# A change to a kernel

A Trainium2 kernel in raw Bass. Each change is traced through the code before it is run; then its result is given, and at the end why.

## The inputs

From the reference program:

~~~python
kernel_name = 'mk_gnn_preln_d2_gnn_r8_460af6'
~~~

The reference program's inputs, by name, type and shape:

~~~text
x: float32 [1250, 512]
src: int32 [21250]
dst: int32 [21250]
node_vec1: float32 [1250, 1]
L0_gnn_f_w1: float32 [64, 16]
L0_gnn_f_b1: float32 [16]
L0_gnn_f_w2: float32 [16, 16]
L0_gnn_f_b2: float32 [16]
L0_gnn_s1_w: float32 [4, 16, 512]
L0_gnn_s1_b: float32 [4, 512]
L0_gnn_b1_w: float32 [4, 16, 512]
L0_gnn_b1_b: float32 [4, 512]
L0_gnn_wq: float32 [4, 512, 512]
L0_gnn_bq: float32 [4, 512]
L0_gnn_wk: float32 [4, 512, 512]
L0_gnn_bk: float32 [4, 512]
L0_gnn_wv: float32 [4, 512, 512]
L0_gnn_bv: float32 [4, 512]
L0_gnn_wo: float32 [4, 512, 512]
L0_gnn_bo: float32 [4, 512]
L0_gnn_s2_w: float32 [4, 16, 512]
L0_gnn_s2_b: float32 [4, 512]
L0_gnn_b2_w: float32 [4, 16, 512]
L0_gnn_b2_b: float32 [4, 512]
L0_gnn_m_w1: float32 [4, 512, 512]
L0_gnn_m_b1: float32 [4, 512]
L0_gnn_m_w2: float32 [4, 512, 512]
L0_gnn_m_b2: float32 [4, 512]
L1_gnn_W1: float32 [512, 512]
L1_gnn_b1: float32 [512]
L1_gnn_W2: float32 [512, 512]
L1_gnn_b2: float32 [512]
~~~

## The kernel

This version passes the check below. Parts that the changes do not touch are left out, as marked.

~~~python
from contextlib import ExitStack
import concourse.bass as bass
from concourse import mybir
ALU = mybir.AluOpType
ACT = mybir.ActivationFunctionType
F32 = mybir.dt.float32
F32R = mybir.dt.float32r
F16 = mybir.dt.float16
BF16 = mybir.dt.bfloat16
I32 = mybir.dt.int32
AX_X = mybir.AxisListType.X
N = 1250
D = 512
E = 21250
L = 4
H = 4
# ... lines 17 to 19 left out
T = 125
NT = N // T
W = 2 * T
NC = NT // 2
KD = D // 128
# ... lines 25 to 28 left out
UNITS = 2 * H
EPS = 1e-5
SCALE = DH ** -0.5
BIG = 1e38
FLOOR = 1e30
MAGIC = 1.5 * 2.0 ** 23
# ... lines 35 to 41 stand in the diff
    counts_dram = nc.dram_tensor("counts_scratch", [N, N], F32, kind="Internal").ap()
    q_dram = nc.dram_tensor("q_scratch", [NC, 128, KD * W], F32, kind="Internal").ap()
    bias_dram = nc.dram_tensor("edge_bias_scratch", [N, N], F32, kind="Internal").ap()
    with ExitStack() as ctx:
        at = [(nc.sbuf_base + 31) // 32 * 32]
        def place(name, shape, dt, where):
            return nc.alloc_sbuf_tensor_at(name, shape, dt, offset=where)
        def region(nbytes):
            start = at[0]
            at[0] += (nbytes + 31) // 32 * 32
            assert at[0] <= nc.sbuf_usable_end, at[0]
            return start
        def sb(name, shape, dt=F32):
            n = 1
            for k in shape[1:]:
                n *= k
            return place(name, shape, dt, region(n * (2 if dt in (F16, BF16) else 4)))
        def sem(name):
            return ctx.enter_context(nc.semaphore(name))
        z = sb("z", [T, NT, D])
        r_kv = region(2 * 4 * KD * N + 2 * 4 * NT * D)
        kT = place("kT", [128, 2, KD, N], F32R, r_kv)
        V = place("V", [T, 2, NT, D], F32R, r_kv + 2 * 4 * KD * N)
        pbuf = sb("pbuf", [T, 2 * N])
# ... lines 66 to 89 stand in the diff
        ident = sb("ident", [128, 128])
        cols = sb("cols", [128, 3 * L * KD + KD])
        eps = sb("eps", [T, 1])
        stats = sb("stats", [T, 2, 6])
        mv = sb("mv", [T, 2, 2])
        lnv = sb("lnv", [T, 2])
        r0 = sb("r0", [T, 2])
        nt_a = sb("nt_a", [T, 2])
        nt_b = sb("nt_b", [T, 2])
        nt_c = sb("nt_c", [T, 2])
        rstd = sb("rstd", [T, 2])
        ztmp = sb("ztmp", [T, 2, D])
        nmx = sb("nmx", [T, 2])
        den = sb("den", [T, 2])
        dmx = sb("dmx", [T, 2])
        rden = sb("rden", [T, 2])
# ... lines 106 to 110 left out
        def packer(start, end):
            cur = [start]
            def pack(name, shape, dt=F32):
# ... lines 114 to 119 left out
                return place(name, shape, dt, here)
            return pack
        kv_end = r_kv + 2 * 4 * (KD * N + NT * D)
        late = packer(r_kv, kv_end)
        counts = late("counts", [T, NT, N])
# ... lines 125 to 131 stand in the diff
        early = packer(r_kv, kv_end)
        early2 = packer(r_bt, r_bt + 2 * 4 * N)
        embT = early2("embT", [2 * NFREQ, N])
        h1T = early("h1T", [C, N])
        oh_src = early("oh_src", [T, QUAD, N], BF16)
        oh_dst = early("oh_dst", [T, QUAD, T + 1], BF16)
        iota16 = early("iota16", [T, N], F16)
        iota_i = early("iota_i", [T, N], I32)
        zeros16 = early("zeros16", [T, D], BF16)
# ... lines 141 to 143 left out
        nb = early("nb", [2 * NFREQ, N])
        ph = early("ph", [2 * NFREQ, N])
# ... lines 146 to 151 left out
        ct = pbuf[:, 0:N]
# ... lines 153 to 168 left out
        ps = ctx.enter_context(nc.psum_tensor("ps", [128, 8, 512], F32))
        psf = ps[:, :, :].rearrange("p b n -> p (b n)")
        ps_S = psf[0:T, 0:N]
        ps_sb = ps[0:T, 0:4, :].rearrange("p (u a) n -> p u a n", u=2)
        ps_T = ps[:, 3:6, :]
        ps_yT = ps[:, 4:6, :]
        ps_q = ps[:, 6:8, :]
        s = {}
        for name in ("x_ld edge_ld small_ld brow_ld ident consts edge_f edge_t edgeT brow_t cols emb_u emb_r emb_f emb emb_h "
                     "h1 cond_mm condT rm rel cand cand_t red red_t tab prefix tabi onehot oh_used ct_mm ct ct_deg ct_t ct_e "
# ... lines 179 to 185 stand in the diff
        block = ctx.enter_context(nc.Block())
        def rows(ap2):
            return ((0, LOW_ROWS), (LOW_ROWS, T))
        def settled(eng):
            eng.sem_inc(s["settled"], 1)
        @block.sync
        def _(sp):
# ... lines 193 to 196 left out
            sp.dma_start(nb[:, :], node_vec1.rearrange("n a -> a n").to_broadcast([2 * NFREQ, N])).then_inc(s["small_ld"], 16)
# ... lines 198 to 201 left out
            for i, b in enumerate((bq, bk, m_b1)):
                sp.dma_start(brow[i * L * KD:(i + 1) * L * KD, :], b.rearrange("l (k p) -> (l k) p", p=128)).then_inc(s["brow_ld"], 16)
            sp.dma_start(brow[3 * L * KD:3 * L * KD + KD, :], g_b1.rearrange("(k p) -> k p", p=128)).then_inc(s["brow_ld"], 16)
            for t in range(NT):
                sp.dma_start(z[:, t, :], x[t * T:(t + 1) * T, :]).then_inc(s["x_ld"], 16)
            def load_w(slot, w, name):
                sp.dma_start(slot, w.rearrange("(k p) n -> p k n", p=128)).then_inc(s[name], 16)
            def lay(w, l):
# ... lines 210 to 219 stand in the diff
                    sp.dma_start(lnw[q:q + C, 0, :], lay(sw, l)).then_inc(s["ldLN"], 16)
                    sp.dma_start(lnw[q + C:q + C + 1, 0, :], row(sbias, l)).then_inc(s["ldLN"], 16)
                    sp.dma_start(lnw[q:q + C, 1, :], lay(bw, l)).then_inc(s["ldLN"], 16)
                    sp.dma_start(lnw[q + C:q + C + 1, 1, :], row(bbias, l)).then_inc(s["ldLN"], 16)
            def load_o(l):
# ... lines 225 to 232 stand in the diff
                    start = g * W + u * T + a
                    view = bias_dram[bass.ds(start, b - a), :] if not isinstance(g, int) else bias_dram[start:start + b - a, :]
                    sp.dma_start(bt[a:b, u, :], view).then_inc(s[f"st{u}"], 16)
# ... lines 236 to 244 stand in the diff
            with sp.Fori(0, NT) as t:
                sp.wait_ge(s["bdone"], t + 1)
# ... lines 247 to 258 stand in the diff
                sp.wait_ge(s["lnS"], 2 * l + 1)
                settled(sp)
                load_ln(l, s2_w, s2_b, b2_w, b2_b)
                with sp.Fori(0, NC - 1) as g:
                    G = l * NC + g
                    sp.wait_ge(s["qg"], AHEAD + H * (G + 1))
                    sp.dma_start(qc_flat, q_view(g + 1)).then_inc(s["q_ld"], 16)
                    for u in range(2):
                        sp.wait_ge(s["ttr"], AHEAD + (UNITS * G + UNITS - 1 + u))
                        load_bias(g + 1, u)
                sp.wait_ge(s["lnS"], 2 * l + 2)
# ... lines 270 to 289 stand in the diff
                    load_o(l + 1)
# ... lines 291 to 296 stand in the diff
            for c in range(NC):
                if c:
                    sp.wait_ge(s["g_xz"], c)
# ... lines 300 to 306 left out
        def _(pool):
            g = nc.gpsimd
            for name in AHEAD_OF:
# ... lines 310 to 314 left out
            g.iota(iota_i[:, :], pattern=[[1, N]], base=0, channel_multiplier=0).then_inc(s["consts"], 1)
# ... lines 316 to 336 left out
            g.memset(lnw[:, :, :], 0.0).then_inc(s["consts"], 1)
            pool.wait_ge(s["consts"], 12)
            g.memset(condS[:, :].bitcast(F32), 0.0).then_inc(s["consts"], 1)
# ... lines 340 to 345 stand in the diff
                g.tensor_scalar(blk_max[:, :, :], cblk[:, :, :], 1.0, None, ALU.max).then_inc(s["bmax"], 1)
                pool.wait_ge(s["bst_out"], AHEAD + t * 16)
                settled(pool)
# ... lines 349 to 352 left out
            def split_ln(i):
                pool.wait_ge(s["ldLN"], 192 * (i + 1))
                pool.wait_ge(s["sb"], AHEAD + NC * i)
                settled(pool)
                g.tensor_copy(lnS[:, :, :], lnw[:, :, :]).then_inc(s["lnhi"], 1)
                pool.wait_ge(s["lnhi"], i + 1)
                settled(pool)
                q = slice(32, 32 + C + 1)
                g.tensor_tensor(lnS[q, :, :], lnw[q, :, :], lnS[q, :, :].bitcast(F32), ALU.subtract).then_inc(s["lnS"], 1)
                pool.wait_ge(s["lnS"], i + 1)
                settled(pool)
            def cond_chunk(f, c):
                pool.wait_ge(s["sb"], AHEAD + f)
                settled(pool)
                g.tensor_copy(condc[:, :], condS[:, bass.ds(c * W, W)].bitcast(F32)).then_inc(s["condc"], 1)
            def q_head(G, h):
                pool.wait_ge(s["q_ld"], 16 * (G + 1))
                settled(pool)
                g.tensor_copy(qg[:, 0, h, :], qc[:, h, :]).then_inc(s["qgh"], 1)
                pool.wait_ge(s["qgh"], H * G + h + 1)
                settled(pool)
                g.tensor_tensor(qg[:, 1, h, :], qc[:, h, :], qg[:, 0, h, :].bitcast(F32), ALU.subtract).then_inc(s["qg"], 1)
# ... lines 375 to 381 stand in the diff
                    g.tensor_copy(vh, ztmp[:, u, :]).then_inc(s["vhi"], 1)
                    pool.wait_ge(s["vhi"], i + 1)
                    g.tensor_tensor(vl, ztmp[:, u, :], vh.bitcast(F32), ALU.subtract).then_inc(s["v_e"], 1)
            pool.wait_ge(s["condS"], 1)
            with pool.Fori(0, L) as l:
                split_ln(2 * l)
                cond_chunk(2 * NC * l, 0)
                with pool.Fori(0, NC - 1) as c:
# ... lines 390 to 395 stand in the diff
                    G = l * NC + g_
                    for h in range(H):
# ... lines 398 to 405 stand in the diff
        def _(act):
            sc = nc.scalar
            act.wait_ge(s["consts"], 14)
            act.wait_ge(s["emb_f"], 1)
            sc.activation(embT[:, :], phr[:, :], ACT.Sin, scale=6.2831850).then_inc(s["emb"], 1)
            act.wait_ge(s["emb_h"], 3)
            act.wait_ge(s["small_ld"], 16 * 5)
            sc.activation(h1T[:, :], psf[0:C, 0:N], ACT.Silu, bias=fb[:, 0:1]).then_inc(s["h1"], 1)
            sc.preload_act_table_set("natural_log_exp_and_others")
            for i, (a, b) in enumerate(COLS):
                act.wait_ge(s["cond_mm"], 3)
                sc.activation(condT[0:C, a:b], psf[0:C, 2048 + a:2048 + b], ACT.Identity, bias=fb[:, 1:2]).then_inc(s["condT"], 1)
            with act.Fori(0, NT) as t:
                act.wait_ge(s["ct_mm"], t + 1)
                act.wait_ge(s["ct_t"], AHEAD + 3 * t)
                act.wait_ge(s["ct_deg"], AHEAD + t)
                sc.activation(ct, ps_S, ACT.Copy).then_inc(s["ct"], 1)
                act.wait_ge(s["cnt_out"], AHEAD + 16 * t)
                for p, (a, b) in enumerate(PIECES):
                    act.wait_ge(s["ct_t"], AHEAD + (t * 3 + p + 1))
                    sc.activation(cblk[:, a:b, :], ps_T[0:T, p, 0:(b - a) * T].rearrange("p (t n) -> p t n", n=T),
                                  ACT.Copy).then_inc(s["ct_e"], 1)
                act.wait_ge(s["bmax"], t + 1)
                sc.activation(blk_ln[:, :, :], blk_max[:, :, :], ACT.Ln).then_inc(s["bln"], 1)
            def rsqrt0(f):
                act.wait_ge(s["stats"], f + 1)
                sc.activation(lnv[:, :], mv[:, :, 1], ACT.Ln, bias=eps[:, :]).then_inc(s["lnv"], 1)
                act.wait_ge(s["lnv"], f + 1)
# ... lines 434 to 457 stand in the diff
                    sc.activation(P[:, u, :], P[:, u, :], ACT.Exp, bias=nmx[:, u:u + 1], scale=-1.0,
                                  accum_out=den[:, u:u + 1]).then_inc(s["exp"], 1)
            def turn_out(U, h, u):
                for i, (a, b) in enumerate(PIECES):
                    act.wait_ge(s["Tp"], AHEAD + 3 * U + i + 1)
                    sc.activation(PT[:, h % 2, 0, a:b, u * T:(u + 1) * T],
                                  ps_T[0:T, i, 0:(b - a) * T].rearrange("p (t n) -> p t n", n=T), ACT.Copy).then_inc(s["Thi"], 1)
            def attn_out(G, h):
                act.wait_ge(s["PV"], H * G + h + 1)
                sc.activation(outTg[:, h, :], ps_q[:, h % 2, 0:W], ACT.Copy).then_inc(s["oT"], 1)
            def attn_group(G, last):
                for k in range(UNITS):
                    h, u = k // 2, k % 2
                    turn_out(UNITS * G + k, h, u)
# ... lines 472 to 478 left out
            F0 = NC
            with act.Fori(0, L) as l:
                f = 2 * NC * l
                rsqrt0(F0 + f)
                with act.Fori(0, NC - 1) as c:
                    yT_out(f + c)
                    rsqrt0(F0 + f + c + 1)
# ... lines 486 to 490 left out
                exp_unit(UNITS * NC * l, 0)
                exp_unit(UNITS * NC * l + 1, 1)
                with act.Fori(0, NC - 1) as g_:
                    attn_group(l * NC + g_, False)
# ... lines 495 to 500 stand in the diff
                    h_out(l, c)
                yT_out(f2 + NC - 1)
                h_out(l, NC - 1)
            fg = 2 * NC * L
            act.wait_ge(s["g_dg"], 1)
            sc.activation(dis_a[:, :], dis_b[:, :], ACT.Ln).then_inc(s["g_dg"], 1)
            act.wait_ge(s["g_dg"], 2)
            sc.activation(dis0[:, :], dis_a[:, :], ACT.Exp, scale=-0.5).then_inc(s["g_dg"], 1)
            for c in range(NC):
                rsqrt0(F0 + fg + c)
                yT_out(fg + c)
            for j in range(KD):
                act.wait_ge(s["g_agd"], j + 1)
                sc.activation(aggT[:, j, :], aggT[:, j, :], ACT.Relu,
                              bias=cols[:, 3 * L * KD + j:3 * L * KD + j + 1]).then_inc(s["g_agT"], 1)
        @block.vector
        def _(dve):
# ... lines 518 to 532 left out
            v.tensor_tensor(phr[:, :], ph[:, :], phr[:, :], ALU.subtract).then_inc(s["emb_f"], 1)
# ... lines 534 to 559 left out
            v.tensor_copy(cols[:, L * KD:], ps[:, 6, L * KD:3 * L * KD + KD]).then_inc(s["cols"], 1)
# ... lines 561 to 587 left out
            v.tensor_tensor(condS[64:64 + C + 1, :], condT[:, :], condS[0:C + 1, :].bitcast(F32), ALU.subtract).then_inc(s["condS"], 1)
            with dve.Fori(0, NT) as t:
# ... lines 590 to 601 left out
                dve.wait_ge(s["ct"], AHEAD + (t + 1))
                v.tensor_reduce(deg[:, bass.ds(t, 1)], ct, AX_X, ALU.add).then_inc(s["ct_deg"], 1)
# ... lines 604 to 615 left out
            def front_norm(f, c):
                dve.wait_ge(s["r0"], f + 1)
                dve.wait_ge(s["stats"], f + 1)
                v.scalar_tensor_tensor(out=nt_a[:, :], in0=mv[:, :, 1], scalar=EPS, in1=r0[:, :], op0=ALU.add,
                                       op1=ALU.mult).then_inc(s["nw"], 1)
                dve.wait_ge(s["nw"], 4 * f + 1)
                v.tensor_tensor(nt_b[:, :], nt_a[:, :], r0[:, :], ALU.mult).then_inc(s["nw"], 1)
                dve.wait_ge(s["nw"], 4 * f + 2)
                v.tensor_scalar(nt_c[:, :], nt_b[:, :], -0.5, 1.5, ALU.mult, ALU.add).then_inc(s["nw"], 1)
                dve.wait_ge(s["nw"], 4 * f + 3)
                v.tensor_tensor(rstd[:, :], nt_c[:, :], r0[:, :], ALU.mult).then_inc(s["nw"], 1)
                dve.wait_ge(s["nw"], 4 * f + 4)
                for u in range(2):
                    e = v.tensor_scalar(xn[:, u, :], tile_of(c, u), mv[:, u, 0:1], rstd[:, u:u + 1], ALU.subtract, ALU.mult)
                e.then_inc(s["xn"], 1)
            def front_mod(f):
                dve.wait_ge(s["sb"], AHEAD + f + 1)
                dve.wait_ge(s["xn"], F0 + f + 1)
                dve.wait_ge(s["yTp"], AHEAD + f)
# ... lines 635 to 642 left out
            F0 = NC
            dve.wait_ge(s["x_ld"], 16 * NT)
            dve.wait_ge(s["ct_t"], AHEAD + 3 * NT)
            for c in range(NC):
                front_stats(c, c)
# ... lines 648 to 656 stand in the diff
                                           op1=ALU.subtract).then_inc(s["k_e"], 1)
            def v_out(l, c):
                dve.wait_ge(s["ldA"], 64 * (l + 1))
                dve.wait_ge(s["v_mm"], l * NC + c + 1)
                dve.wait_ge(s["v_e"], AHEAD + 2 * (l * NC + c))
                for u in range(2):
                    v.tensor_tensor(ztmp[:, u, :], ps_q[0:T, u, :], bvb[:, :], ALU.add).then_inc(s["vt"], 1)
            def score_max(G, U, u, first):
                dve.wait_ge(s["S"], U + 1)
                dve.wait_ge(s[f"st{u}"], 32 * (G + 1))
                if not first:
                    dve.wait_ge(s["Tp"], AHEAD + (3 * (U - 1)))
                settled(dve)
                v.tensor_tensor_reduce(out=P[:, u, :], in0=ps_S, in1=bt[:, u, :], scale=-1.0, scalar=FLOOR,
                                       op0=ALU.add, op1=ALU.min, accum_out=nmx[:, u:u + 1]).then_inc(s["ttr"], 1)
            def normalise(U, u):
                dve.wait_ge(s["exp"], U + 1)
                v.tensor_scalar(dmx[:, u:u + 1], den[:, u:u + 1], 1e-30, None, ALU.max).then_inc(s["dmx"], 1)
                dve.wait_ge(s["dmx"], U + 1)
                v.reciprocal(rden[:, u:u + 1], dmx[:, u:u + 1]).then_inc(s["rden"], 1)
                dve.wait_ge(s["rden"], U + 1)
                v.tensor_scalar(P[:, u, :], P[:, u, :], rden[:, u:u + 1], None, ALU.mult).then_inc(s["P"], 1)
            def turn_low(U, h, u):
                for i, (a, b) in enumerate(PIECES):
                    dve.wait_ge(s["Thi"], 3 * U + i + 1)
                    o = PT[:, h % 2, :, a:b, u * T:(u + 1) * T]
                    v.tensor_tensor(o[:, 1], ps_T[0:T, i, 0:(b - a) * T].rearrange("p (t n) -> p t n", n=T),
                                    o[:, 0].bitcast(F32), ALU.subtract).then_inc(s["Te"], 1)
            def attn_add(l, g_):
                dve.wait_ge(s["ldO"], 32 * (l + 1))
                G = l * NC + g_
                for u in range(2):
                    dve.wait_ge(s["wo_mm"], 2 * G + u + 1)
                    v.tensor_tensor(ztmp[:, u, :], ps_q[0:T, u, :], bob[:, :], ALU.add).then_inc(s["zt"], 1)
                for u in range(2):
                    dve.wait_ge(s["zt"], 2 * G + u + 1)
                    v.tensor_tensor(tile_of(g_, u), tile_of(g_, u), ztmp[:, u, :], ALU.add).then_inc(s["zB"], 1)
            def mlp_add(l, c):
                dve.wait_ge(s["ldM"], 48 * (l + 1))
                a = l * NC + c
                for u in range(2):
                    dve.wait_ge(s["o_mm"], 2 * a + u + 1)
                    v.tensor_tensor(ztmp[:, u, :], ps_q[0:T, u, :], b2b[:, :], ALU.add).then_inc(s["zct"], 1)
                for u in range(2):
                    dve.wait_ge(s["zct"], 2 * a + u + 1)
                    v.tensor_tensor(tile_of(c, u), tile_of(c, u), ztmp[:, u, :], ALU.add).then_inc(s["zC"], 1)
            def attn_chunk(l, g_, last):
                G = l * NC + g_
                for k in range(UNITS):
                    n = k + 2
                    if n < UNITS or not last:
                        score_max(G + n // UNITS, UNITS * G + n, n % 2, False)
                    turn_low(UNITS * G + k, k // 2, k % 2)
                    if n < UNITS or not last:
                        normalise(UNITS * G + n, n % 2)
                attn_add(l, g_)
            dve.wait_ge(s["z0"], NC)
            with dve.Fori(0, L) as l:
                f = 2 * NC * l
                dve.wait_ge(s["zC"], AHEAD + f)
                front_stats(F0 + f, 0)
# ... lines 718 to 728 stand in the diff
                    score_max(l * NC, UNITS * NC * l + u, u, True)
                    normalise(UNITS * NC * l + u, u)
                with dve.Fori(0, NC - 1) as g_:
                    attn_chunk(l, g_, False)
                attn_chunk(l, NC - 1, True)
                dve.wait_ge(s["zB"], AHEAD + f + 2 * NC)
                dve.wait_ge(s["Tp"], AHEAD + 3 * UNITS * NC * (l + 1))
                f2 = 2 * NC * l + NC
# ... lines 737 to 747 stand in the diff
            v.tensor_tensor(dis_a[:, :], dis_b[:, :], dis0[:, :], ALU.mult).then_inc(s["g_dg"], 1)
            dve.wait_ge(s["g_dg"], 4)
            v.tensor_tensor(dis_a[:, :], dis_a[:, :], dis0[:, :], ALU.mult).then_inc(s["g_dg"], 1)
            dve.wait_ge(s["g_dg"], 5)
            v.tensor_scalar(dis_b[:, :], dis_a[:, :], -0.5, 1.5, ALU.mult, ALU.add).then_inc(s["g_dg"], 1)
# ... lines 753 to 758 stand in the diff
            dve.wait_ge(s["g_cnt"], 16 * NT)
            for t in range(NT):
                e = v.tensor_tensor(counts[:, t, t * T:(t + 1) * T], counts[:, t, t * T:(t + 1) * T], ident[0:T, 0:T], ALU.add)
            e.then_inc(s["g_A"], 1)
            fg = 2 * NC * L
            dve.wait_ge(s["zC"], AHEAD + fg)
            for c in range(NC):
                dve.wait_ge(s["g_x"], 32 * (c + 1))
                v.tensor_tensor(z[:, 2 * c:2 * c + 2, :], z[:, 2 * c:2 * c + 2, :], xs[:, :, :], ALU.add).then_inc(s["g_xz"], 1)
                dve.wait_ge(s["g_xz"], c + 1)
                front_stats(F0 + fg + c, c)
                front_norm(F0 + fg + c, c)
# ... lines 771 to 776 stand in the diff
                                    ALU.mult).then_inc(s["g_hs"], 1)
            dve.wait_ge(s["g_bc"], 1)
            v.tensor_copy(disb[:, :], psf[:, 0:N]).then_inc(s["g_disb"], 1)
            dve.wait_ge(s["g_disb"], 1)
            for j in range(KD):
                dve.wait_ge(s["g_ag"], j + 1)
                o = 1536 * (j % 2)
                v.tensor_tensor(aggT[:, j, :], psf[:, o:o + N], disb[:, :], ALU.mult).then_inc(s["g_agd"], 1)
            for t in range(NT):
                dve.wait_ge(s["g_hs_mm"], NT + t + 1)
                v.tensor_scalar(hs[:, t, :], ps_q[0:T, t % 2, :], dis[:, t:t + 1], None, ALU.mult).then_inc(s["g_hs"], 1)
# ... lines 788 to 794 left out
        def _(pe):
            mm = nc.tensor.matmul
# ... lines 797 to 814 left out
            for a, b in COLS:
                mm(psf[0:C, a:b], fw1[:, :], embT[:, a:b], start=True, stop=True).then_inc(s["emb_h"], 1)
            pe.wait_ge(s["h1"], 1)
            pe.wait_ge(s["cols"], 1)
            pe.wait_ge(s["tabi"], 1)
            pe.wait_ge(s["edgeT"], 1)
            for a, b in COLS:
                mm(psf[0:C, 2048 + a:2048 + b], fw2[:, :], h1T[:, a:b], start=True, stop=True).then_inc(s["cond_mm"], 1)
            pe.wait_ge(s["consts"], 14)
            pe.wait_ge(s["condT"], 3)
            mm(ps[0:T, 7, :], zeros16[:, 0:T], zeros16[:, :], start=True, stop=True).then_inc(s["oh_used"], QUAD)
            with pe.Fori(0, NT) as t:
                quads = pe.value_load(tab[0:1, bass.ds(t + NT, 1)], min_val=1, max_val=EC // QUAD + 1)
                before = pe.value_load(tab[0:1, bass.ds(t + 2 * NT, 1)], min_val=0, max_val=(EC // QUAD + 1) * NT)
                pe.wait_ge(s["ct"], AHEAD + t)
# ... lines 830 to 842 left out
                pe.wait_ge(s["ct"], AHEAD + t + 1)
                pe.wait_ge(s["ct_e"], AHEAD + 3 * t)
                for p, (a, b) in enumerate(PIECES):
                    for m in range(a, b):
                        e = turn(ps_T[0:T, p, (m - a) * T:(m - a + 1) * T], ct[:, m * T:(m + 1) * T], ident[0:T, 0:T])
                    e.then_inc(s["ct_t"], 1)
            def product(out_, lhs, rhs, start, stop):
                for i, (a, b) in enumerate(((0, 0), (0, 1), (1, 0))):
                    e = mm(out_, lhs(a), rhs(b), start=start and i == 0, stop=stop and i == 2)
                return e
            def scale_bias(f, i):
# ... lines 854 to 856 left out
                for u in range(2):
                    for a in range(2):
                        e = mm(ps_sb[:, u, a, :], condc[:, u * T:(u + 1) * T], lnS[:, a, :], start=True, stop=True)
                e.then_inc(s["sb"], 1)
            def turn_y(f, k_e=None):
                pe.wait_ge(s["y"], AHEAD + f + 1)
                pe.wait_ge(s["yT"], AHEAD + f)
                if k_e is not None:
                    pe.wait_ge(s["k_e"], AHEAD + k_e)
                for k in range(KD):
                    for u in range(2):
# ... lines 868 to 909 stand in the diff
                pe.wait_ge(s["qg"], AHEAD + (H * G + h + 1))
                pe.wait_ge(s["ttr"], AHEAD + U)
                for a, b in COLS:
                    e = product(psf[0:T, a:b], lambda i: qg[:, i, h, u * T:(u + 1) * T], lambda i: kT[:, i, h, a:b], True, True)
                e.then_inc(s["S"], 1)
            def turn_probs(U, u):
                pe.wait_ge(s["P"], U + 1)
                pe.wait_ge(s["Te"], AHEAD + 3 * U)
                for p, (a, b) in enumerate(PIECES):
                    for m in range(a, b):
                        e = turn(ps_T[0:T, p, (m - a) * T:(m - a + 1) * T], P[:, u, m * T:(m + 1) * T], ident[0:T, 0:T])
                    e.then_inc(s["Tp"], 1)
            def attend(G, h, part):
                ms = (range(0, NT // 2), range(NT // 2, NT), range(NT))[part]
                if part != 1:
                    pe.wait_ge(s["Te"], AHEAD + 3 * UNITS * G + 3 * (2 * h + 2))
                    if h < 2:
                        pe.wait_ge(s["zB"], AHEAD + 2 * G)
                    else:
                        pe.wait_ge(s["oT"], H * G + h - 1)
                for m in ms:
                    e = product(ps_q[:, h % 2, 0:W], lambda i: V[:, i, m, h * DH:(h + 1) * DH], lambda i: PT[:, h % 2, i, m, :],
                                m == 0, m == NT - 1)
                if part != 0:
                    e.then_inc(s["PV"], 1)
            def attn_group(l, g_, last):
                G = l * NC + g_
                for k in range(UNITS):
                    n = k + 2
                    if n < UNITS or not last:
                        scores(G + n // UNITS, UNITS * G + n, n % UNITS // 2, n % 2)
                    turn_probs(UNITS * G + k, k % 2)
                    if k >= 2:
                        attend(G, k // 2 - 1, k % 2)
                attend(G, H - 1, 2)
# ... lines 945 to 951 stand in the diff
                pe.wait_ge(s["zC"], AHEAD + 2 * NC * l)
                settled(pe)
                turn_y(2 * NC * l)
                with pe.Fori(0, NC - 1) as c:
                    project(l, c, True)
                project(l, NC - 1, False)
                pe.wait_ge(s["k_e"], AHEAD + KD * NC * (l + 1))
                pe.wait_ge(s["v_e"], AHEAD + 2 * NC * (l + 1))
                for u in range(2):
                    scores(l * NC, UNITS * NC * l + u, 0, u)
                with pe.Fori(0, NC - 1) as g_:
                    attn_group(l, g_, False)
                attn_group(l, NC - 1, True)
                pe.wait_ge(s["ttr"], AHEAD + UNITS * NC * (l + 1))
                pe.wait_ge(s["Te"], AHEAD + 3 * UNITS * NC * (l + 1))
                scale_bias(2 * NC * l + NC, 2 * l + 1)
                turn_y(2 * NC * l + NC)
                pe.wait_ge(s["zB"], AHEAD + 2 * NC * (l + 1))
                settled(pe)
                with pe.Fori(0, NC - 1) as c:
# ... lines 972 to 985 stand in the diff
                e = mm(psf[:, a:b], ones[:, :], diags[:, a:b], start=True, stop=True)
            e.then_inc(s["g_bc"], 1)
# ... lines 988 to 990 left out
            for j in range(KD):
# ... lines 992 to 994 left out
                for a, b in COLS:
                    for m in range(NT):
                        e = mm(psf[:, o + a:o + b], hs[:, m, j * 128:(j + 1) * 128], counts[:, m, a:b],
# ... lines 998 to 1008 stand in the diff
                if t >= 2:
                    pe.wait_ge(s["g_fin"], t - 1)
                for m in range(NT):
                    e = mm(ps[0:T, t % 2, :], counts[:, m, t * T:(t + 1) * T], hs[:, m, :], start=(m == 0), stop=(m == NT - 1))
                e.then_inc(s["g_ft"], 1)
_P = "L0_gnn_"
_INS = ["x", "src", "dst", "node_vec1"] + [_P + n for n in (
    "f_w1 f_b1 f_w2 f_b2 s1_w s1_b b1_w b1_b wq bq wk bk wv bv wo bo s2_w s2_b b2_w b2_b m_w1 m_b1 m_w2 m_b2").split()] + [
# ... lines 1017 to 1032 left out
~~~

## The check

Each version is built for the chip and then run in the instruction-level simulator with its race detector on. The run must end, and the outputs must be finite and agree with the reference within bounds. A version can fail by a data race, a semaphore race, a deadlock, NaN or inf, wrong values, a read of memory that it has not written, or a refusal by the build. The simulator fills memory that was never written with NaN and refuses most reads of bytes that still belong to an earlier tile. The race detector takes semaphore waits and drains, with what follows from them, as order. Queue order serves between TensorE's matmuls and transposes, except in the row-tile case below; on another engine it does not order a compute instruction's write after an earlier compute instruction's read, whatever the distance. It also counts as data races, when nothing orders them, two engines on one PSUM bank and 32-partition quadrant, reads included; two matmuls from different row tiles of one tiling mode into one bank and quadrant; and two Pool instructions in which different Q7 cores both read or both write the same 16 partitions, the cores being counted from each operand's start partition. A wait on an engine's compute instruction covers its earlier compute instructions. Most reads of SBUF or PSUM bytes last written under another tensor's name are refused, padding included.

## Change 1, to the kernel above

~~~diff
--- before.py
+++ after.py
@@ -35,7 +35,7 @@
 COLS = [(0, 512), (512, 1024), (1024, N)]
 PIECES = [(0, 4), (4, 8), (8, NT)]
 AHEAD = 1
-AHEAD_OF = "sb y yT yTp zC v_e ct ct_t ct_deg ct_e bst_out ttr Te zB k_e Tp cnt_out q_st qg".split()
+AHEAD_OF = "sb y yT yTp zC v_e ct ct_t ct_deg ct_e bst_out ttr Te zB k_e Tp cnt_out q_st qg wa vt".split()
 LOW_ROWS = 112
 def build(nc, x, src, dst, node_vec1, f_w1, f_b1, f_w2, f_b2, s1_w, s1_b, b1_w, b1_b, wq, bq, wk, bk, wv, bv,
           wo, bo, s2_w, s2_b, b2_w, b2_b, m_w1, m_b1, m_w2, m_b2, g_W1, g_b1, g_W2, g_b2, out):
@@ -66,24 +66,27 @@
         P = pbuf[:, :].rearrange("p (b n) -> p b n", b=2)
         xn = pbuf[:, 0:2 * D].rearrange("p (u d) -> p u d", u=2)
         y = pbuf[:, 2 * D:4 * D].rearrange("p (u d) -> p u d", u=2)
-        r_pt = region(2 * 2 * 4 * NT * W)
+        r_pt = region(2 * 2 * 4 * NT * W + 2 * 4 * N)
         PT = place("PT", [T, 2, 2, NT, W], F32R, r_pt)
-        wa = place("wa", [128, 3, KD, D], F32, r_pt)
-        WQ, WK, WV = (wa[:, i] for i in range(3))
-        r_bt = region(2 * 4 * N)
+        wa = place("wa", [128, 3, 2, KD, D], F32R, r_pt)
+        WV, WK, WQ = (wa[:, i] for i in range(3))
+        r_bt = r_pt + 2 * 2 * 4 * NT * W
         bt = place("bt", [T, 2, N], F32, r_bt)
-        wm = sb("wm", [128, 3, KD, D])
-        WO, M1, M2 = (wm[:, i] for i in range(3))
+        r_wm = region(4 * 3 * KD * D)
+        wm = place("wm", [128, 3, KD, D], F32, r_wm)
+        WO = wm[:, 0]
+        wa_raw = place("wa_raw", [128, 3, KD, D], F32, r_kv)
+        wmS = place("wmS", [128, 2, 2, KD, D], F32R, r_kv + 4 * 3 * KD * D)
+        hT = place("hT", [128, 2, KD, W], F32R, r_kv + 4 * 7 * KD * D)
         lnw = sb("lnw", [KC, 2, D])
         lnS = sb("lnS", [KC, 2, D], F32R)
         bvb = sb("bvb", [T, D])
         bob = sb("bob", [T, D])
         b2b = sb("b2b", [T, D])
         outTg = sb("outTg", [128, KD, W])
-        yTc = outTg
         r_qg = region(2 * 4 * KD * W)
         qg = place("qg", [128, 2, KD, W], F32R, r_qg)
-        hTc = place("hTc", [128, KD, W], F32, r_qg)
+        yT = place("yT", [128, 2, KD, W], F32R, r_qg)
         qc = sb("qc", [128, KD, W])
         condS = sb("condS", [KC, N], F32R)
         condc = sb("condc", [KC, W], F32R)
@@ -125,7 +128,8 @@
         disb = late("disb", [128, N])
         aggT = late("aggT", [128, KD, N])
         ones = late("ones", [T, 128])
-        hs = place("hs", [T, NT, D], F32, r_pt + 2 * 4 * KD * D)
+        hs = place("hs", [T, NT, D], F32, r_wm)
+        W2 = place("W2", [128, KD, D], F32, r_pt + 2 * 4 * KD * D)
         late2 = packer(r_bt, r_bt + 2 * 4 * N)
         diags = late2("diags", [T, N])
         xs = late2("xs", [T, 2, D])
@@ -179,7 +183,7 @@
                      "bmax bln bmask bdone bst_out cnt_out condS0 condS lnhi lnS onesr "
                      "bn stats lnv r0 nw xn sb ysc y yTp yT condc condc_used "
                      "ldA ldLN ldO ldM q_mm q_e k_mm k_e v_mm v_e "
-                     "S ttr exp dmx rden P Tp Te PV oT wo_mm zt zB st0 st1 qg qgh q_st q_ld khi vt vhi Thi "
+                     "S ttr exp dmx rden P Tp Te PV oT wo_mm zt zB st0 st1 qg qgh q_st q_ld khi vt vhi Thi wa_hi wa wm_hi wmS yThi hhi hraw ldG "
                      "h_mm h_e o_mm zct zC "
                      "g_cnt g_x g_xz g_A g_dg g_diag g_bc g_disb g_hs_mm g_hs g_ag g_agd g_agT g_ft g_fin g_fz g_out z0 settled").split():
             s[name] = sem(name)
@@ -210,10 +214,10 @@
                 return w[bass.ds(l, 1)].rearrange("a k n -> (a k) n") if not isinstance(l, int) else w[l]
             def row(b, l):
                 return b[bass.ds(l, 1), :] if not isinstance(l, int) else b[l:l + 1, :]
-            def load_attn(l):
-                load_w(WQ, lay(wq, l), "ldA")
-                load_w(WK, lay(wk, l), "ldA")
-                load_w(WV, lay(wv, l), "ldA")
+            def load_attn(l, to):
+                load_w(to[:, 0], lay(wv, l), "ldA")
+                load_w(to[:, 1], lay(wk, l), "ldA")
+                load_w(to[:, 2], lay(wq, l), "ldA")
                 sp.dma_start(bvb[:, :], row(bv, l).to_broadcast([T, D])).then_inc(s["ldA"], 16)
             def load_ln(l, sw, sbias, bw, bbias):
                 for q in (0, 32, 64):
@@ -225,8 +229,8 @@
                 load_w(WO, lay(wo, l), "ldO")
                 sp.dma_start(bob[:, :], row(bo, l).to_broadcast([T, D])).then_inc(s["ldO"], 16)
             def load_m(l):
-                load_w(M1, lay(m_w1, l), "ldM")
-                load_w(M2, lay(m_w2, l), "ldM")
+                load_w(wm[:, 1], lay(m_w1, l), "ldM")
+                load_w(wm[:, 2], lay(m_w2, l), "ldM")
                 sp.dma_start(b2b[:, :], row(m_b2, l).to_broadcast([T, D])).then_inc(s["ldM"], 16)
             def load_bias(g, u):
                 for a, b in ((0, LOW_ROWS), (LOW_ROWS, T)):
@@ -236,9 +240,10 @@
             def q_view(c):
                 return q_dram[c] if isinstance(c, int) else q_dram[bass.ds(c, 1)].rearrange("a p n -> (a p) n")
             qc_flat = qc[:, :, :].rearrange("p k n -> p (k n)")
-            load_attn(0)
+            load_attn(0, wm)
             sp.wait_ge(s["consts"], 14)
             load_ln(0, s1_w, s1_b, b1_w, b1_b)
+            sp.wait_ge(s["wa"], AHEAD + 3)
             load_o(0)
             load_m(0)
             by_tile = [d.rearrange("(a p) m -> p a m", p=T) for d in (counts_dram, bias_dram)]
@@ -247,12 +252,14 @@
                 for d, blk, name in zip(by_tile, (cblk, blk_bias), ("cnt_out", "bst_out")):
                     sp.dma_start(d[:, :, bass.ds(t * T, T)], blk[:, :, :]).then_inc(s[name], 16)
             sp.wait_ge(s["bst_out"], AHEAD + 16 * NT)
-            load_bias(0, 0)
-            load_bias(0, 1)
             def layer(l, last):
                 with sp.Fori(0, NC) as c:
                     sp.wait_ge(s["q_e"], KD * (l * NC + c + 1))
                     sp.dma_start(q_view(c), qc_flat).then_inc(s["q_st"], 16)
+                sp.wait_ge(s["q_mm"], KD * NC * (l + 1))
+                settled(sp)
+                for u in range(2):
+                    load_bias(0, u)
                 sp.wait_ge(s["q_st"], AHEAD + 16 * NC * (l + 1))
                 settled(sp)
                 sp.dma_start(qc_flat, q_view(0)).then_inc(s["q_ld"], 16)
@@ -270,20 +277,14 @@
                 settled(sp)
                 if not last:
                     load_ln(l + 1, s1_w, s1_b, b1_w, b1_b)
-                    for u in range(2):
-                        sp.wait_ge(s["ttr"], AHEAD + (UNITS * NC * (l + 1) - 1 + u))
-                        load_bias(0, u)
                 sp.wait_ge(s["PV"], H * NC * (l + 1))
                 settled(sp)
                 if not last:
-                    load_attn(l + 1)
+                    load_attn(l + 1, wa_raw)
                 else:
-                    load_w(WQ, g_W1, "ldA")
-                    load_w(WK, g_W2, "ldA")
+                    for i in range(3):
+                        load_w(wa_raw[:, i], g_W1, "ldA")
                     sp.dma_start(bvb[:, :], g_b2.rearrange("(a n) -> a n", a=1).to_broadcast([T, D])).then_inc(s["ldA"], 16)
-                    sp.wait_ge(s["cnt_out"], AHEAD + 16 * NT)
-                    for t in range(NT):
-                        sp.dma_start(counts[:, t, :], counts_dram[t * T:(t + 1) * T, :]).then_inc(s["g_cnt"], 16)
                 sp.wait_ge(s["zB"], AHEAD + (2 * NC * (l + 1)))
                 settled(sp)
                 if not last:
@@ -291,6 +292,12 @@
                 sp.wait_ge(s["zC"], AHEAD + (2 * NC * (l + 1)))
                 if not last:
                     load_m(l + 1)
+                else:
+                    sp.wait_ge(s["wa"], AHEAD + 3 * (L + 1))
+                    load_w(W2[:, :, :], g_W2, "ldG")
+                    sp.wait_ge(s["cnt_out"], AHEAD + 16 * NT)
+                    for t in range(NT):
+                        sp.dma_start(counts[:, t, :], counts_dram[t * T:(t + 1) * T, :]).then_inc(s["g_cnt"], 16)
             with sp.Fori(0, L - 1) as l:
                 layer(l, False)
             layer(L - 1, True)
@@ -340,6 +347,18 @@
             pool.wait_ge(s["consts"], 13)
             g.memset(lnS[:, :, :].bitcast(F32), 0.0).then_inc(s["consts"], 1)
             pool.wait_ge(s["consts"], 14)
+            def split_wa(raw, l, i):
+                n = 3 * l + i
+                pool.wait_ge(s["ldA"], 64 * (l + 1))
+                settled(pool)
+                g.tensor_copy(wa[:, i, 0], raw[:, i]).then_inc(s["wa_hi"], 1)
+                pool.wait_ge(s["wa_hi"], n + 1)
+                settled(pool)
+                g.tensor_tensor(wa[:, i, 1], raw[:, i], wa[:, i, 0].bitcast(F32), ALU.subtract).then_inc(s["wa"], 1)
+            pool.wait_ge(s["emb_h"], len(COLS))
+            settled(pool)
+            for i in range(3):
+                split_wa(wm, 0, i)
             with pool.Fori(0, NT) as t:
                 pool.wait_ge(s["ct_e"], AHEAD + 3 * (t + 1))
                 settled(pool)
@@ -375,7 +394,7 @@
             def v_split(l, c):
                 for u in range(2):
                     i = 2 * (l * NC + c) + u
-                    pool.wait_ge(s["vt"], i + 1)
+                    pool.wait_ge(s["vt"], AHEAD + i + 1)
                     settled(pool)
                     vh = V[:, 0, bass.ds(2 * c + u, 1), :].rearrange("p a d -> p (a d)")
                     vl = V[:, 1, bass.ds(2 * c + u, 1), :].rearrange("p a d -> p (a d)")
@@ -390,6 +409,8 @@
                     cond_chunk(2 * NC * l + c + 1, c + 1)
                     v_split(l, c)
                 v_split(l, NC - 1)
+                pool.wait_ge(s["v_mm"], NC * (l + 1))
+                settled(pool)
                 for h in range(H):
                     q_head(l * NC, h)
                 with pool.Fori(0, NC - 1) as g_:
@@ -398,8 +419,10 @@
                         pool.wait_ge(s["S"], UNITS * G + 2 * h + 2)
                         q_head(G + 1, h)
                 split_ln(2 * l + 1)
-                with pool.Fori(0, NC) as c:
+                for c in range(NC):
                     cond_chunk(2 * NC * l + NC + c, c)
+                    if c >= 2:
+                        split_wa(wa_raw, l + 1, c - 2)
             pool.wait_ge(s["zC"], AHEAD + 2 * NC * L)
             g.memset(ones[:, :], 1.0).then_inc(s["onesr"], 1)
         @block.scalar
@@ -434,24 +457,30 @@
                 sc.activation(r0[:, :], lnv[:, :], ACT.Exp, scale=-0.5).then_inc(s["r0"], 1)
             def yT_out(f):
                 act.wait_ge(s["yTp"], AHEAD + f + 1)
-                sc.activation(yTc[:, :, :].rearrange("p (a k) n -> p a (k n)", a=2), ps_yT[:, :, 0:2 * W], ACT.Copy).then_inc(s["yT"], 1)
+                sc.activation(yT[:, 0].rearrange("p (a k) n -> p a (k n)", a=2), ps_yT[:, :, 0:2 * W], ACT.Copy).then_inc(s["yThi"], 1)
             def q_out(l, c):
-                act.wait_ge(s["q_mm"], l * NC + c + 1)
                 act.wait_ge(s["q_st"], AHEAD + 16 * (l * NC + c))
                 act.wait_ge(s["qg"], AHEAD + H * NC * l)
                 for j in range(KD):
+                    act.wait_ge(s["q_mm"], KD * (l * NC + c) + (j | 1) + 1)
                     sc.activation(qc[:, j, :], ps_q[:, j // 2, (j % 2) * W:(j % 2 + 1) * W], ACT.Identity,
                                   bias=cols[:, bass.ds(l * KD + j, 1)], scale=SCALE).then_inc(s["q_e"], 1)
             def k_out(l, c):
-                act.wait_ge(s["k_mm"], l * NC + c + 1)
                 for j in range(KD):
+                    act.wait_ge(s["k_mm"], KD * (l * NC + c) + (j | 1) + 1)
                     sc.activation(kT[:, 0, j, bass.ds(c * W, W)], ps_yT[:, j // 2, (j % 2) * W:(j % 2 + 1) * W], ACT.Identity,
                                   bias=cols[:, bass.ds(l * KD + (L * KD + j), 1)]).then_inc(s["khi"], 1)
             def h_out(l, c):
-                act.wait_ge(s["h_mm"], l * NC + c + 1)
                 for j in range(KD):
-                    sc.activation(hTc[:, j, :], ps_q[:, j // 2, (j % 2) * W:(j % 2 + 1) * W], ACT.Relu,
-                                  bias=cols[:, bass.ds(2 * L * KD + l * KD + j, 1)]).then_inc(s["h_e"], 1)
+                    act.wait_ge(s["h_mm"], KD * (l * NC + c) + (j | 1) + 1)
+                    for o, name in ((hT[:, 0, j, :], "hhi"), (qc[:, j, :], "hraw")):
+                        sc.activation(o, ps_q[:, j // 2, (j % 2) * W:(j % 2 + 1) * W], ACT.Relu,
+                                      bias=cols[:, bass.ds(2 * L * KD + l * KD + j, 1)]).then_inc(s[name], 1)
+            def split_m(l):
+                act.wait_ge(s["ldM"], 48 * (l + 1))
+                act.wait_ge(s["PV"], H * NC * (l + 1))
+                for i in range(2):
+                    sc.activation(wmS[:, i, 0], wm[:, 1 + i], ACT.Copy).then_inc(s["wm_hi"], 1)
             def exp_unit(U, u):
                 act.wait_ge(s["ttr"], AHEAD + U + 1)
                 if u is not None:
@@ -495,6 +524,7 @@
                 attn_group(l * NC + NC - 1, True)
                 f2 = 2 * NC * l + NC
                 rsqrt0(F0 + f2)
+                split_m(l)
                 with act.Fori(0, NC - 1) as c:
                     yT_out(f2 + c)
                     rsqrt0(F0 + f2 + c + 1)
@@ -648,9 +678,20 @@
                 front_norm(c, c)
                 dve.wait_ge(s["xn"], c + 1)
                 v.tensor_scalar(z[:, 2 * c:2 * c + 2, :], xn, 0.0, None, ALU.max).then_inc(s["z0"], 1)
+            def yT_low(f):
+                dve.wait_ge(s["yThi"], f + 1)
+                v.tensor_tensor(yT[:, 1].rearrange("p (a k) n -> p a (k n)", a=2), ps_yT[:, :, 0:2 * W],
+                                yT[:, 0].bitcast(F32).rearrange("p (a k) n -> p a (k n)", a=2), ALU.subtract).then_inc(s["yT"], 1)
+            def h_low(l, c):
+                for j in range(KD):
+                    dve.wait_ge(s["hraw"], KD * (l * NC + c) + j + 1)
+                    v.tensor_tensor(hT[:, 1, j, :], qc[:, j, :], hT[:, 0, j, :].bitcast(F32), ALU.subtract).then_inc(s["h_e"], 1)
+            def split_m(l, i):
+                dve.wait_ge(s["wm_hi"], 2 * l + i + 1)
+                v.tensor_tensor(wmS[:, i, 1], wm[:, 1 + i], wmS[:, i, 0].bitcast(F32), ALU.subtract).then_inc(s["wmS"], 1)
             def k_out(l, c):
-                dve.wait_ge(s["khi"], KD * (l * NC + c + 1))
                 for j in range(KD):
+                    dve.wait_ge(s["khi"], KD * (l * NC + c) + (j | 1) + 1)
                     v.scalar_tensor_tensor(out=kT[:, 1, j, bass.ds(c * W, W)], in0=ps_yT[:, j // 2, (j % 2) * W:(j % 2 + 1) * W],
                                            scalar=cols[:, bass.ds(l * KD + (L * KD + j), 1)],
                                            in1=kT[:, 0, j, bass.ds(c * W, W)].bitcast(F32), op0=ALU.add,
@@ -718,11 +759,13 @@
                 front_norm(F0 + f, 0)
                 front_mod(f)
                 with dve.Fori(0, NC - 1) as c:
+                    yT_low(f + c)
                     front_stats(F0 + f + c + 1, c + 1)
+                    front_norm(F0 + f + c + 1, c + 1)
                     k_out(l, c)
-                    front_norm(F0 + f + c + 1, c + 1)
                     front_mod(f + c + 1)
                     v_out(l, c)
+                yT_low(f + NC - 1)
                 k_out(l, NC - 1)
                 v_out(l, NC - 1)
                 for u in range(2):
@@ -737,11 +780,17 @@
                 front_stats(F0 + f2, 0)
                 front_norm(F0 + f2, 0)
                 front_mod(f2)
+                split_m(l, 0)
+                split_m(l, 1)
                 with dve.Fori(0, NC - 1) as c:
+                    yT_low(f2 + c)
                     front_stats(F0 + f2 + c + 1, c + 1)
                     front_norm(F0 + f2 + c + 1, c + 1)
+                    h_low(l, c)
                     front_mod(f2 + c + 1)
                     mlp_add(l, c)
+                yT_low(f2 + NC - 1)
+                h_low(l, NC - 1)
                 mlp_add(l, NC - 1)
             v.tensor_scalar(dis_b[:, :], deg[:, :], 1.0, None, ALU.add).then_inc(s["g_dg"], 1)
             dve.wait_ge(s["g_dg"], 3)
@@ -753,6 +802,7 @@
             dve.wait_ge(s["g_dg"], 6)
             v.tensor_tensor(dis[:, :], dis_b[:, :], dis0[:, :], ALU.mult).then_inc(s["g_dg"], 1)
             dve.wait_ge(s["g_dg"], 7)
+            dve.wait_ge(s["wa"], AHEAD + 3 * (L + 1))
             for t in range(NT):
                 e = v.tensor_scalar(diags[:, t * T:(t + 1) * T], ident[0:T, 0:T], dis[:, t:t + 1], None, ALU.mult)
             e.then_inc(s["g_diag"], 1)
@@ -771,6 +821,7 @@
                 dve.wait_ge(s["xn"], F0 + fg + c + 1)
                 dve.wait_ge(s["yTp"], AHEAD + fg + c)
                 v.tensor_scalar(y, xn, 0.0, None, ALU.max).then_inc(s["y"], 1)
+                yT_low(fg + c)
                 for u in range(2):
                     dve.wait_ge(s["g_hs_mm"], 2 * c + u + 1)
                     v.tensor_scalar(hs[:, 2 * c + u, :], ps_q[0:T, u, :], dis[:, 2 * c + u:2 * c + u + 1], None,
@@ -868,42 +919,44 @@
                         o = (k % 2) * W + u * T
                         e = turn(ps_yT[:, k // 2, o:o + T], y[:, u, k * 128:(k + 1) * 128], ident[0:T, 0:T])
                 e.then_inc(s["yTp"], 1)
-            def features(out_banks, w, rhs):
+            def features(out_banks, w, rhs, name):
                 for j in range(KD):
                     for k in range(KD):
-                        e = mm(out_banks[:, j // 2, (j % 2) * W:(j % 2 + 1) * W], w[:, k, j * 128:(j + 1) * 128], rhs[:, k, :],
-                               start=(k == 0), stop=(k == KD - 1))
-                return e
+                        e = product(out_banks[:, j // 2, (j % 2) * W:(j % 2 + 1) * W], lambda i: w[:, i, k, j * 128:(j + 1) * 128],
+                                    lambda i: rhs[:, i, k, :], k == 0, k == KD - 1)
+                    e.then_inc(s[name], 1)
             def nodes(u, lhs, w):
                 for k in range(KD):
-                    e = mm(ps_q[0:T, u, :], lhs[:, k, u * T:(u + 1) * T], w[:, k, :], start=(k == 0), stop=(k == KD - 1))
+                    e = product(ps_q[0:T, u, :], lambda i: lhs[:, i, k, u * T:(u + 1) * T], lambda i: w[:, i, k, :],
+                                k == 0, k == KD - 1)
                 return e
             def project(l, c, more):
                 a, f = l * NC + c, 2 * NC * l + c
                 pe.wait_ge(s["yT"], AHEAD + f + 1)
-                pe.wait_ge(s["ldA"], 64 * (l + 1))
-                pe.wait_ge(s["v_e"], AHEAD + 2 * a)
-                features(ps_q, WQ, yTc).then_inc(s["q_mm"], 1)
-                features(ps_yT, WK, yTc).then_inc(s["k_mm"], 1)
+                pe.wait_ge(s["wa"], AHEAD + 3 * (l + 1))
+                pe.wait_ge(s["vt"], AHEAD + 2 * a)
+                features(ps_q, WQ, yT, "q_mm")
+                features(ps_yT, WK, yT, "k_mm")
                 if more:
                     scale_bias(f + 1, 2 * l)
                 pe.wait_ge(s["q_e"], KD * (a + 1))
                 for u in range(2):
-                    e = nodes(u, yTc, WV)
+                    e = nodes(u, yT, WV)
                 e.then_inc(s["v_mm"], 1)
                 if more:
                     turn_y(f + 1, KD * (a + 1))
             def mlp(l, c, more):
                 a, f = l * NC + c, 2 * NC * l + NC + c
                 pe.wait_ge(s["yT"], AHEAD + f + 1)
-                pe.wait_ge(s["ldM"], 48 * (l + 1))
+                pe.wait_ge(s["wmS"], 2 * l + 1)
                 pe.wait_ge(s["zC"], AHEAD + 2 * a)
-                features(ps_q, M1, yTc).then_inc(s["h_mm"], 1)
+                features(ps_q, wmS[:, 0], yT, "h_mm")
                 if more:
                     scale_bias(f + 1, 2 * l + 1)
                 pe.wait_ge(s["h_e"], KD * (a + 1))
-                for u in range(2):
-                    nodes(u, hTc, M2).then_inc(s["o_mm"], 1)
+                pe.wait_ge(s["wmS"], 2 * l + 2)
+                for u in range(2):
+                    nodes(u, hT, wmS[:, 1]).then_inc(s["o_mm"], 1)
                 if more:
                     turn_y(f + 1)
             def scores(G, U, h, u):
@@ -945,7 +998,9 @@
                 pe.wait_ge(s["oT"], H * (G + 1))
                 pe.wait_ge(s["ldO"], 32 * (l + 1))
                 for u in range(2):
-                    nodes(u, outTg, WO).then_inc(s["wo_mm"], 1)
+                    for k in range(KD):
+                        e = mm(ps_q[0:T, u, :], outTg[:, k, u * T:(u + 1) * T], WO[:, k, :], start=(k == 0), stop=(k == KD - 1))
+                    e.then_inc(s["wo_mm"], 1)
             pe.wait_ge(s["ct_e"], AHEAD + 3 * NT)
             with pe.Fori(0, L) as l:
                 scale_bias(2 * NC * l, 2 * l)
@@ -972,14 +1027,14 @@
                     mlp(l, c, True)
                 mlp(l, NC - 1, False)
             fg = 2 * NC * L
-            pe.wait_ge(s["ldA"], 64 * L + 48)
+            pe.wait_ge(s["wa"], AHEAD + 3 * (L + 1))
             pe.wait_ge(s["zC"], AHEAD + 2 * NC * L)
             for c in range(NC):
                 turn_y(fg + c)
                 pe.wait_ge(s["yT"], AHEAD + fg + c + 1)
                 pe.wait_ge(s["g_hs"], 2 * c)
                 for u in range(2):
-                    nodes(u, yTc, WQ).then_inc(s["g_hs_mm"], 1)
+                    nodes(u, yT, WV).then_inc(s["g_hs_mm"], 1)
             pe.wait_ge(s["g_diag"], 1)
             pe.wait_ge(s["onesr"], 1)
             for a, b in COLS:
@@ -998,11 +1053,12 @@
                                start=(m == 0), stop=(m == NT - 1))
                 e.then_inc(s["g_ag"], 1)
             pe.wait_ge(s["g_agT"], KD)
+            pe.wait_ge(s["ldG"], 16)
             for t in range(NT):
                 if t >= 2:
                     pe.wait_ge(s["g_hs"], NT + t - 1)
                 for k in range(KD):
-                    e = mm(ps_q[0:T, t % 2, :], aggT[:, k, t * T:(t + 1) * T], WK[:, k, :], start=(k == 0), stop=(k == KD - 1))
+                    e = mm(ps_q[0:T, t % 2, :], aggT[:, k, t * T:(t + 1) * T], W2[:, k, :], start=(k == 0), stop=(k == KD - 1))
                 e.then_inc(s["g_hs_mm"], 1)
             pe.wait_ge(s["g_hs"], 2 * NT)
             for t in range(NT):
~~~

### Trace

1. Hunks in order.
- AHEAD_OF gains `wa` and `vt`.
- `r_pt` becomes one region for PT and bt. `wa` becomes [128,3,2,KD,D] F32R over it, and `r_bt` becomes `r_pt`+40000. `wm` gets `r_wm`; `wa_raw`, `wmS` and `hT` lie in `r_kv`. `yT` shares `r_qg` with `qg`.
- `hs` moves to `r_wm`, and `W2` sits at `r_pt`+16384.
- Eight semaphores are added.
- SP: weights load to `wm` (layer 0) or `wa_raw`; `load_bias(0,u)` moves behind `q_mm`; the tail loads move behind `wa` and `zC`.
- Pool: `split_wa`, a `v_mm` wait, a static chunk loop.
- ACT: high halves, per-bank waits, `hraw` into `qc`, `split_m`.
- DVE: `yT_low`, `h_low`, `split_m`, `front_norm` moved, a `wa` wait.
- PE: three-product `features` and `nodes`, counts per j, new waits.

2. Sizes. PT is 2·2·4·10·250 = 40000 bytes and bt is 10000. `wa` is 3·2·4·512·4 = 49152, inside 50000. It covers PT and 9152 bytes of bt. WV is 0–16384, WK 16384–32768, WQ 32768–49152. In `r_kv` (80960), `wa_raw` is 0–24576, `wmS` 24576–57344, `hT` 57344–65344. Regions before came to 40000+10016 and now come to 50016, so there is no growth.

3. Who may hold `r_pt` when Pool first writes `wa`? The printed overlap is `embT` in `r_bt`. `pool.wait_ge(s["emb_h"], len(COLS))` waits for all three matmuls that read it. Other early placements are left out (lines 141–143, 146–151, 153–168) and are not guessed at.

4. First split. `ldA` reaches 64 from three weight loads and `bvb`. n = 0, 1, 2 with `wa_hi` waits 1, 2, 3. `wa` reaches 1+3 = 4. SP's `sp.wait_ge(s["wa"], AHEAD + 3)` stands ahead of `load_o(0)` and `load_m(0)`, so the raw weights are not overwritten early. SP issues the inputs Pool needs before that wait, so no cycle forms.

5. Later splits. At l=0, c=2,3,4 gives i=0,1,2 and n=3,4,5; `wa` reaches 7, which is layer 1's wait `AHEAD + 3*(l+1)`. The split waits for `ldA` 128. SP issues those loads after `PV` 20, so PT reads are over, and the bt reads too, since `PV` follows `P`, which follows `ttr`. Could Pool's stop at c=2 starve PE? SP's path to `load_attn` needs `lnS` and `PV`, not the MLP, so no. At l=3 the waits are `ldA` 320 = 64·5 and `wa` 16; the last layer loads `g_W1` three times plus `bvb`, giving the 64.

6. bt against WQ. `load_bias(0,u)` follows `q_mm` ≥ KD·NC·(l+1) = 20 at l=0, the last increment of the last chunk's Q product, so WQ is fully read. `st{u}` still gets five loads of 32 per layer, which fits `32 * (G + 1)`.

7. `yT` against `qg`. Pool writes `qg` after `pool.wait_ge(s["v_mm"], NC * (l + 1))`, the last product over `yT`. ACT writes `yT` again only after `yTp`, which PE raises behind every scores matmul over `qg`. DVE's reads of `yT[:, 0]` raise `yT`, which PE awaits before it reads.

8. PSUM 4–5. ACT reads, raises `yThi`; DVE reads after it, raises `yT`; PE rewrites after `yT` AHEAD+f+1. In `k_out`, j=0,1 wait for count 2 and j=2,3 for 4, so ACT takes bank 4 while PE writes bank 5. DVE waits for `khi` 2 before bank 4 and for 4 before bank 5. `q_out` and `h_out` split banks 6 and 7 alike. PE reuses `ps_q` after `q_e` or `h_e`. A second start in a bank clears written-bits, as the PSUM page of the Trainium skill describes, but the earlier half-bank group is finished by then.

9. `project` now waits for `vt` AHEAD+2a in place of `v_e`. `ps_q` is read only by `v_out`, which raises `vt`, so the bank is safe. Does a `ztmp` reader lose its order? `v_out` keeps its own `v_e` wait. If the hidden lines of `front_mod` touched `ztmp`, its `sb` wait follows `condc` from a Pool instruction issued behind `v_split` of the previous chunk, and a wait covers earlier ones. Pool's wait moved to `AHEAD + i + 1`, matching the head start.

10. `front_norm` moved ahead of `k_out`. It overwrites `xn`, which `front_mod` read. `yT_low(f+c)` stands earlier on DVE and waits for `yThi`, which follows `yTp`, which follows `y`. The order comes through semaphores, not the queue.

11. MLP buffers. ACT writes `wmS` after `PV` ≥ 20(l+1), so kT and V are done. DVE waits `wm_hi` 2l+i+1; PE waits `wmS` 2l+1, then 2l+2. `qc` is overwritten after `h_mm`; Pool's last `qc` reads raised `qg`, which PE awaited for scores. `h_low` waits `hraw`, which covers the earlier `hhi` write. The next `qc` write by ACT waits for PE work behind `h_e`. Next layer's kT and V writes follow `k_mm` and `vt`, both behind PE's use of `wmS` and `hT`.

12. Reload of raw weights. `load_m(l+1)` follows `zC`, behind `o_mm`, behind `wmS`. `wa_raw` is next written to as kT after `k_mm`, and PE awaited `wa`, so Pool's reads are over.

13. Tail. `counts` (0–50000 of `r_kv`) loads after `zC` and `wa` 16. `diags` and `xs` overlap WQ bytes; DVE waits `wa` for one and SP for the other. `W2` covers WK's high half, last touched by the final split; PE waits `ldG` 16. `hs` is 20480 bytes in `r_wm`; DVE's own read of `wm` is ordered through `wmS`, PE and `o_mm`. The first layer uses WV, which holds `g_W1`.

14. Legality and names. F32R operands are paired in each product and produced by rounding writers; free sizes 250 and 512 stay within one bank. Pool touches SBUF only. DVE takes one PSUM input in `yT_low`. kT, V, PT, bt and qg are wholly rewritten under their names before each read.

15. Waiting cycles in the MLP loop. ACT `yT_out` → DVE `yT_low`, stats → ACT `rsqrt0`; PE features → ACT `h_out` → DVE `h_low` → PE `nodes`. `front_mod` needs `sb`, which PE issues before its `h_e` wait. No cycle shows.

16. Weighing. No fault is met in the printed lines. The riskiest new access is Pool writing `wa` over PT and bt at the next layer's split; it closes at `pool.wait_ge(s["ldA"], 64 * (l + 1))`, whose loads stand behind SP's `PV` wait. Residual doubt lies in early tensors whose placement is left out. The forecast is a pass.

Verdict before the run: it passes the check (chance of passing: 77 in 100).

### Result

The version passed the check.

## Why change 1 passed

A near version failed with a data race:

~~~text
PsumBankConflict: PSUM bank conflict (core 0): Activation READ(ps) and the earlier PE WRITE(ps) both use PSUM bank 6, partitions 0-31, and nothing orders them: the earlier instruction is PE instruction #811 and engine Activation is only synchronized with PE instructions through #799.
Prior Instruction I-3609 :  PE Matmult out=[dt.float32@ps_set+3322:[[4096, 128], [1, 250]]] in=[dt.float32r@yT_67_set+750:[[2000, 128], [1, 250]], dt.float32r@wa_54_set+11904:[[12288, 128], [1, 128]]] start_tensor_calc=False stop_tensor_calc=True tile_size=(128, 128) tile_position=(0, 0)  update:S[q_mm]++1
[cut]
~~~

From that version to this one (the hunks that bear on the fault; 3 others are left out):

~~~diff
--- before.py
+++ after.py
@@ -463,15 +463,15 @@
                 act.wait_ge(s["qg"], AHEAD + H * NC * l)
                 for j in range(KD):
-                    act.wait_ge(s["q_mm"], KD * (l * NC + c) + j + 1)
+                    act.wait_ge(s["q_mm"], KD * (l * NC + c) + (j | 1) + 1)
                     sc.activation(qc[:, j, :], ps_q[:, j // 2, (j % 2) * W:(j % 2 + 1) * W], ACT.Identity,
                                   bias=cols[:, bass.ds(l * KD + j, 1)], scale=SCALE).then_inc(s["q_e"], 1)
             def k_out(l, c):
                 for j in range(KD):
-                    act.wait_ge(s["k_mm"], KD * (l * NC + c) + j + 1)
+                    act.wait_ge(s["k_mm"], KD * (l * NC + c) + (j | 1) + 1)
                     sc.activation(kT[:, 0, j, bass.ds(c * W, W)], ps_yT[:, j // 2, (j % 2) * W:(j % 2 + 1) * W], ACT.Identity,
                                   bias=cols[:, bass.ds(l * KD + (L * KD + j), 1)]).then_inc(s["khi"], 1)
             def h_out(l, c):
                 for j in range(KD):
-                    act.wait_ge(s["h_mm"], KD * (l * NC + c) + j + 1)
+                    act.wait_ge(s["h_mm"], KD * (l * NC + c) + (j | 1) + 1)
                     for o, name in ((hT[:, 0, j, :], "hhi"), (qc[:, j, :], "hraw")):
                         sc.activation(o, ps_q[:, j // 2, (j % 2) * W:(j % 2 + 1) * W], ACT.Relu,
@@ -692,5 +692,5 @@
             def k_out(l, c):
                 for j in range(KD):
-                    dve.wait_ge(s["khi"], KD * (l * NC + c) + j + 1)
+                    dve.wait_ge(s["khi"], KD * (l * NC + c) + (j | 1) + 1)
                     v.scalar_tensor_tensor(out=kT[:, 1, j, bass.ds(c * W, W)], in0=ps_yT[:, j // 2, (j % 2) * W:(j % 2 + 1) * W],
                                            scalar=cols[:, bass.ds(l * KD + (L * KD + j), 1)],
~~~

The place most easily broken is PSUM banks 6 and 7, where `features` now signals once per `j` while each 250-column product fills just under half of a 512-column bank. Products `j` = 0 and 1 share bank 6. The deciding line is `act.wait_ge(s["q_mm"], KD * (l * NC + c) + (j | 1) + 1)`. At `j` = 0 it asks for two increments in the current chunk, so ACT reads bank 6 only after both halves are written, while PE may already work in bank 7.

The near version waited for `j + 1`. Its message names a PE write at element 3322, which is bank 6's start, 3072, plus 250: product `j` = 1. The `wa` offset 11904 is 2·4096 + 2048 + 3·512 + 128, so it is the low half of `WQ`, `k` = 3, the last matmul of that product. ACT was ordered only through #799, twelve instructions before #811, and one product has 4·3 = 12 matmuls. The ACT read is likely `q_out` at `j` = 0.

The rule is the message's, and the PSUM page of the Trainium skill agrees: two engines must not touch one bank and quadrant together, even at different columns. `k_out` and `h_out` received the same `j | 1`, as did DVE's `khi` wait, which keeps its reads off the bank ACT is reading; the near run did not reach a verdict on those.

The trace in hindsight. The forecast was right. Step 8 decided it: it took `j` = 0, 1 at count 2 and `j` = 2, 3 at count 4, put ACT and PE in separate banks, and carried the same argument to `q_out`, `h_out` and DVE's `khi` waits. Step 9's words that `ps_q` is read only by `v_out` hold for the V product alone: `q_out`, `h_out`, `attn_out`, `attn_add` and `mlp_add` read those banks too, under other waits. Step 5's order for the reuse of PT and bt also holds. Steps 3, 9 and 10 rested partly on left-out lines: early placements, and the bodies of `scale_bias` and `front_mod`. The pass settles those doubts for the simulator's check; a run on the chip was not run.

To carry over. When a semaphore raised once per phase is split into one increment per product, count how many products share a PSUM bank, and make the reader wait for the last product in that bank rather than for its own columns.
